# A change to a kernel

A Trainium2 kernel in Tile for eight cores. Each change is traced through the code before it is run; then its result is given, and at the end why.

## The inputs

From the reference program:

~~~python
kernel_name = 'mk_conv_seq_d1_conv_nchw256_4e88a3'
~~~

The reference program's inputs, by name, type and shape, before any split over the cores:

~~~text
x: bfloat16 [32, 256, 80, 80]
L0_conv_w1: bfloat16 [128, 256]
L0_conv_bn1_g: bfloat16 [128]
L0_conv_bn1_b: bfloat16 [128]
L0_conv_bn1_m: bfloat16 [128]
L0_conv_bn1_v: bfloat16 [128]
L0_conv_router_w: bfloat16 [4, 128]
L0_conv_router_b: bfloat16 [4]
L0_conv_ew: bfloat16 [4, 128, 128, 3, 3]
L0_conv_ebn_g: bfloat16 [4, 128]
L0_conv_ebn_b: bfloat16 [4, 128]
L0_conv_ebn_m: bfloat16 [4, 128]
L0_conv_ebn_v: bfloat16 [4, 128]
L0_conv_w3: bfloat16 [256, 128]
L0_conv_bn3_g: bfloat16 [256]
L0_conv_bn3_b: bfloat16 [256]
L0_conv_bn3_m: bfloat16 [256]
L0_conv_bn3_v: bfloat16 [256]
~~~

## The kernel

This version passes the check below.

~~~python
from concourse import bass, mybir
from concourse.libnrt import PhysicalAddress, get_dma_mask_from_physical, logical_to_physical_core_id
from concourse.masks import make_identity
BF = mybir.dt.bfloat16
F32 = mybir.dt.float32
ALU = mybir.AluOpType
ACTF = mybir.ActivationFunctionType
AX = mybir.AxisListType
NB = 4
T = 800
H2 = 400
TT = 100
NT = T // TT
NX = 8
ND = 6
UNITS = 33
AL = 2
E = 4
EPS = 0.001
P0 = "L0_conv_"
def input_shard_spec():
    return {}
def _pa(logical):
    return PhysicalAddress.from_phys(logical_to_physical_core_id(logical, 0))
def kernel(tc, ins, outs):
    nc = tc.nc
    out = outs[0]
    POOL = mybir.EngineType.Pool
    pid = nc.partition_id()
    is0 = pid == 0
    not0 = pid != 0
    oo = out[:].rearrange("b (h c) y x -> b c h (y x)", h=2)
    xx = ins["x"][:].rearrange("b (h c) y x -> b c h (y x)", h=2)
    with (
        tc.sbuf_pool(name="const", bufs=1) as cp,
        tc.sbuf_pool(name="slots", bufs=1) as sp,
        tc.sbuf_pool(name="xin", bufs=3) as xp,
        tc.sbuf_pool(name="work", bufs=2) as wp,
        tc.sbuf_pool(name="yes", bufs=5) as yp,
        tc.sbuf_pool(name="fin", bufs=3) as fp,
        tc.sbuf_pool(name="route", bufs=2) as rp,
        tc.psum_pool(name="mm", bufs=4) as pp,
    ):
        x0 = [sp.tile([128, 2 * H2], BF, name=f"x0{i}") for i in range(2)]
        xring = [sp.tile([128, 2 * T], BF, name=f"xr{i}") for i in range(NX)]
        slots = [sp.tile([128, 8, 2 * T], BF, name=f"slot{i}") for i in range(NB)]
        ident = cp.tile([128, 128], BF, name="ident")
        xgs, xis, parts, wds, yes, prs, pos, sos, fins = {}, {}, {}, {}, {}, {}, {}, {}, {}
        def place(u, r):
            return (0, r * T + u * H2, H2) if u < 2 else (u - 1, r * T, T)
        def ntok(u):
            return H2 if u < 2 else T
        def xtile(u):
            return x0[u][:] if u < 2 else xring[u % NX][:]
        def hv(ap, n):
            return ap[:, :2 * n].rearrange("p (h t) -> p h t", h=2)
        def jv(ap, n):
            return ap[:, :n].rearrange("p (j t) -> p j t", t=H2)
        def conv(u):
            n = ntok(u)
            nj = n // H2
            xt = hv(xtile(u), n)
            ps = pp.tile([128, 2, 512], F32, name="ps", tag="mm")
            for k in range(2):
                for j in range(nj):
                    nc.tensor.matmul(ps[:, j, :H2], lhsT=w1T[:, k, :], rhs=xt[:, k, j * H2:(j + 1) * H2], start=(k == 0), stop=(k == 1))
            xis[u] = xi = fp.tile([128, T], BF, name="xi")
            nc.scalar.activation(out=jv(xi, n), in_=ps[:, :nj, :H2], func=ACTF.Silu, scale=sc[:, 0:1], bias=sh[:, 0:1])
        def route_l(u):
            xi = xis[u]
            nt = ntok(u) // TT
            pl = pp.tile([128, NT, E], F32, name="pl", tag="mm")
            for t in range(nt):
                nc.tensor.matmul(pl[:TT, t, :], lhsT=xi[:, t * TT:(t + 1) * TT], rhs=rwT[:], start=True, stop=True)
            def small(name, *shape):
                return rp.tile([128, NT, *shape], F32, name=name)[:TT, :nt]
            L = small("L", E)
            nc.vector.tensor_tensor(out=L, in0=pl[:TT, :nt], in1=rbt[:TT, :nt], op=ALU.add)
            parts[u] = L, small("rank", E), small("mask", E), small("ml", E), rp.tile([128, NT], F32, name="s2")[:TT, :nt], small("d", E), small("gt", E, E), small("eq", E, E)
        def route_steps(u):
            L, rank, mask, ml, s2, d, gt, eq = parts[u]
            nt = ntok(u) // TT
            v = nc.vector
            lj = L.unsqueeze(2).to_broadcast([TT, nt, E, E])
            le = L.unsqueeze(3).to_broadcast([TT, nt, E, E])
            return [
                lambda: v.tensor_tensor(out=eq, in0=lj, in1=le, op=ALU.is_equal),
                lambda: v.tensor_tensor(out=gt, in0=lj, in1=le, op=ALU.is_gt),
                lambda: v.tensor_tensor(out=eq, in0=eq, in1=tri[:TT, :nt], op=ALU.mult),
                lambda: v.tensor_tensor(out=gt, in0=gt, in1=eq, op=ALU.add),
                lambda: v.tensor_reduce(out=rank, in_=gt, axis=AX.X, op=ALU.add),
                lambda: v.tensor_scalar(out=mask, in0=rank, scalar1=1.5, scalar2=None, op0=ALU.is_lt),
                lambda: v.tensor_tensor(out=ml, in0=mask, in1=L, op=ALU.mult),
                lambda: v.tensor_reduce(out=s2, in_=ml, axis=AX.X, op=ALU.add),
                lambda: v.scalar_tensor_tensor(out=d, in0=s2.unsqueeze(2).to_broadcast([TT, nt, E]), scalar=-0.5, in1=L, op0=ALU.mult, op1=ALU.add),
            ]
        def run(steps):
            for f in steps:
                f()
        def route_r(u):
            run(route_steps(u)[:5])
        def route_m(u):
            run(route_steps(u)[5:])
        def route_t(u):
            L, rank, mask, ml, s2, d, gt, eq = parts[u]
            nt = ntok(u) // TT
            nc.scalar.activation(out=d, in_=d, func=ACTF.Tanh)
            wds[u] = wd = rp.tile([128, NT, E], BF, name="wd")
            nc.vector.scalar_tensor_tensor(out=wd[:TT, :nt], in0=d, scalar=1.0, in1=mask, op0=ALU.add, op1=ALU.mult)
        def expert(u, e):
            xi, n = xis[u], ntok(u)
            nj = n // H2
            pe_ = pp.tile([128, 2, 512], F32, name="pe_", tag="mm")
            for j in range(nj):
                nc.tensor.matmul(pe_[:, j, :H2], lhsT=ewT[:, e, :], rhs=xi[:, j * H2:(j + 1) * H2], start=True, stop=True)
            yes[u, e] = ye = yp.tile([128, T], BF, name="ye")
            nc.scalar.activation(out=jv(ye, n), in_=pe_[:, :nj, :H2], func=ACTF.Silu, scale=sc[:, 1 + e:2 + e], bias=sh[:, 1 + e:2 + e])
        def weigh(u, e):
            if e == 0:
                prs[u] = wp.tile([128, E, T], BF, name="pr")
            wd, ye, pr, n = wds[u], yes[u, e], prs[u], ntok(u)
            pb = pp.tile([128, 2, 512], F32, name="pb", tag="mm")
            for t in range(n // TT):
                j, q = divmod(t, NT // 2)
                nc.tensor.matmul(pb[:, j, q * TT:(q + 1) * TT], lhsT=wd[:TT, t, e:e + 1].to_broadcast([TT, 128]), rhs=ident[:TT, :TT], start=True, stop=True)
            nc.vector.tensor_tensor(out=jv(pr[:, e, :], n), in0=pb[:, :n // H2, :H2], in1=jv(ye, n), op=ALU.mult)
        def proj(u, e):
            pr = prs[u]
            for h in range(2):
                if e == 0:
                    pos[u, h] = pp.tile([128, 2, 512], F32, name="po", tag="mm")
                for j in range(ntok(u) // H2):
                    nc.tensor.matmul(pos[u, h][:, j, :H2], lhsT=w3T[:, h, :], rhs=pr[:, e, j * H2:(j + 1) * H2], start=(e == 0), stop=(e == E - 1))
        def last_act(u):
            n = ntok(u)
            for h in range(2):
                sos[u, h] = so = wp.tile([128, T], BF, name="so")
                nc.scalar.activation(out=jv(so, n), in_=pos[u, h][:, :n // H2, :H2], func=ACTF.Silu, scale=sc[:, 5 + h:6 + h], bias=sh[:, 5 + h:6 + h])
        def add_steps(u):
            n = ntok(u)
            fins[u] = fp.tile([128, 2 * T], BF, name="fin")
            fin, xt = hv(fins[u], n), hv(xtile(u), n)
            return [
                lambda: nc.vector.tensor_tensor(out=fin[:, 0, :], in0=sos[u, 0][:, :n], in1=xt[:, 0, :], op=ALU.add),
                lambda: nc.vector.tensor_tensor(out=fin[:, 1, :], in0=sos[u, 1][:, :n], in1=xt[:, 1, :], op=ALU.add),
            ]
        def last_add(u):
            run(add_steps(u))
        def xsrc(u, r):
            b, c, n = place(u, r)
            return xx[b][:, :, c:c + n]
        def senders(u):
            h = 1 + (u + NX - NB) % 7
            order = [2, 4, 6, 1, 5, 3, 7]
            return order if u < 2 else [q for q in order if q != h] + [h]
        def send(u):
            s = u % NB
            n = ntok(u)
            slot, fin = slots[s], fins[u]
            helped = range(ND, UNITS)
            lx, sx = u + 6, u + NX - NB
            if lx in helped:
                xgs[lx] = xp.tile([128, 2 * T], BF, name="xg")
            for arm in tc.SwitchCoreId([POOL], n=128):
                r = arm.logical % 8
                base = arm.logical - r
                me = int(arm)
                if r == 0:
                    if NB <= u + AL < UNITS:
                        z = (u + AL) % NB
                        done = u + AL - NB
                        free = 0xFFFF
                        peers = []
                        for q in (4, 5, 6, 7, 1, 2, 3):
                            to = _pa(base + q)
                            bit = 1 << ((get_dma_mask_from_physical(me, to.phys) & free).bit_length() - 1)
                            free &= ~bit
                            peers.append((to, bit))
                        to, bit = peers[0]
                        cc.remote_sem_update(ack[z], pid=to.pnc, routing_id=to.rid, dma_engine_mask=bit, release=[slots[z][:]] + ([xtile(done)] if done >= 2 else []))
                        cc.remote_dma_fused([
                            bass.RemoteDMATransfer(dma_engine_mask=bit, srcs=[], dsts=[bass.Dst(None, rid=to.rid, pnc=to.pnc, write_sem=ack[z].sem)])
                            for to, bit in peers[1:]
                        ])
                    total = {q: bin(get_dma_mask_from_physical(_pa(base + q).phys, me)).count("1") for q in range(1, 8)}
                    for q in senders(u):
                        cc.wait_inc(recv[s * 7 + q - 1], total[q], acquire=[slot[:, q:q + 1, :2 * n]])
                    if sx in helped:
                        cc.wait_inc(xrecv[sx % NX], total[1 + sx % 7], acquire=[xtile(sx)])
                else:
                    to = _pa(base)
                    mask = get_dma_mask_from_physical(me, to.phys)
                    if u >= NB:
                        cc.wait_inc(ack[s], 1, block_collective=True)
                    cc.remote_dma(slot[:, r, :2 * n], fin[:, :2 * n], remote_sem=recv[s * 7 + r - 1], pid=to.pnc, routing_id=to.rid, dma_engine_mask=mask)
                    if sx in helped and r == 1 + sx % 7:
                        cc.remote_dma(xtile(sx), xgs[sx][:], remote_sem=xrecv[sx % NX], pid=to.pnc, routing_id=to.rid, dma_engine_mask=mask)
                    if lx in helped:
                        nc.gpsimd.dma_start(out=hv(xtile(lx), T), in_=xsrc(lx, r))
                        if r == 1 + lx % 7:
                            nc.gpsimd.dma_start(out=hv(xgs[lx], T), in_=xsrc(lx, 0))
            for r in [0] + senders(u):
                b, c, n = place(u, r)
                src = hv(fin[:] if r == 0 else slot[:, r], n)
                nc.sync.dma_start(out=oo[b][:, :, c:c + n], in_=src, cond=is0)
        vec1 = cp.tile([4, 128], BF, name="vec1")
        for i, n in ((2, "bn1_m"), (1, "bn1_b")):
            nc.gpsimd.dma_start(out=vec1[i:i + 1, :], in_=ins[P0 + n][:].unsqueeze(0))
        with tc.collective(replica_groups=[list(range(8))], shared_outs=[s[:] for s in slots] + [x[:] for x in xring], sems=8 * NB + NX) as cc:
            recv, ack, xrecv = cc.sems[:7 * NB], cc.sems[7 * NB:8 * NB], cc.sems[8 * NB:]
            def load(u):
                b, c, n = place(u, 0)
                nc.sync.dma_start(out=hv(xtile(u), n), in_=xx[b][:, :, bass.ds(pid * T + c, n)])
            w1r = cp.tile([128, 256], BF, name="w1r")
            vece = cp.tile([16, 128], BF, name="vece")
            vec3 = cp.tile([8, 128], BF, name="vec3")
            rwr = cp.tile([4, 128], BF, name="rwr")
            rbb = cp.tile([128, E], BF, name="rbb")
            ewr = cp.tile([128, E, 1152], BF, name="ewr")
            w3r = cp.tile([128, 2, 128], BF, name="w3r")
            w1T = cp.tile([128, 2, 128], BF, name="w1T")
            rwT = cp.tile([128, E], BF, name="rwT")
            ewT = cp.tile([128, E, 128], BF, name="ewT")
            w3T = cp.tile([128, 2, 128], BF, name="w3T")
            vt = cp.tile([128, 28], F32, name="vt")
            sc = cp.tile([128, 7], F32, name="sc")
            sh = cp.tile([128, 7], F32, name="sh")
            var = cp.tile([128, 7], F32, name="var")
            half = cp.tile([128, 7], F32, name="half")
            rbt = cp.tile([128, NT, E], F32, name="rbt")
            tri = cp.tile([128, NT, E, E], F32, name="tri")
            warm = cp.tile([128, 1], F32, name="warm")
            def tr(dst, src, n, m, act=False):
                ps = pp.tile([128, 128], BF, name="tps", tag="mm")
                nc.tensor.transpose(ps[:m, :n], src, ident[:n, :n])
                if act:
                    nc.scalar.copy(dst, ps[:m, :n])
                else:
                    nc.vector.tensor_copy(dst, ps[:m, :n])
            def tr2(dst, src):
                ps = pp.tile([128, 2, 128], BF, name="tps2", tag="mm")
                for i in range(2):
                    nc.tensor.transpose(ps[:, i, :], src[i], ident[:])
                nc.scalar.copy(dst, ps[:])
            def tr_ew(e):
                tr2(ewT[:, e:e + 2, :], [ewr[:, e + i, :].rearrange("o (c k) -> o c k", k=9)[:, :, 4] for i in range(2)])
            def scales_a(o, n, base):
                s = slice(o, o + n)
                nc.vector.tensor_scalar(out=var[:, s], in0=vt[:, base + 3 * n:base + 4 * n], scalar1=EPS, scalar2=None, op0=ALU.add)
                nc.gpsimd.tensor_tensor(out=var[:, s], in0=var[:, s], in1=half[:, s], op=ALU.pow)
            def scale_steps(o, n, base):
                s = slice(o, o + n)
                v = nc.vector
                return [
                    lambda: v.tensor_tensor(out=sc[:, s], in0=var[:, s], in1=vt[:, base:base + n], op=ALU.mult),
                    lambda: v.tensor_tensor(out=sh[:, s], in0=sc[:, s], in1=vt[:, base + 2 * n:base + 3 * n], op=ALU.mult),
                    lambda: v.tensor_tensor(out=sh[:, s], in0=vt[:, base + n:base + 2 * n], in1=sh[:, s], op=ALU.subtract),
                ]
            def spin(k):
                ps = pp.tile([128, 128], F32, name="spin", tag="mm")
                for _ in range(k):
                    nc.tensor.matmul(ps[:], lhsT=ident[:], rhs=ident[:], start=True, stop=True)
            ew = ins[P0 + "ew"][:]
            def load_ew(e):
                nc.sync.dma_start(out=ewr[:, e], in_=ew[e].rearrange("o c a b -> o (c a b)"))
            with tc.manual_schedule():
                load(0)
                for i, n in ((3, "bn1_v"), (0, "bn1_g")):
                    nc.scalar.dma_start(out=vec1[i:i + 1, :], in_=ins[P0 + n][:].unsqueeze(0))
                nc.scalar.dma_start(out=w1r[:], in_=ins[P0 + "w1"][:])
                nc.scalar.dma_start(out=ewr[:, 0], in_=ew[0].rearrange("o c a b -> o (c a b)"))
                make_identity(nc, ident[:])
                nc.gpsimd.dma_start(out=rwr[:], in_=ins[P0 + "router_w"][:])
                load_ew(1)
                for eng, i, n in ((nc.sync, 3, "ebn_v"), (nc.sync, 0, "ebn_g"), (nc.gpsimd, 2, "ebn_m"), (nc.gpsimd, 1, "ebn_b")):
                    eng.dma_start(out=vece[4 * i:4 * i + 4, :], in_=ins[P0 + n][:])
                nc.vector.memset(warm[:], 0.0)
                nc.scalar.activation(out=warm[:], in_=warm[:], func=ACTF.Silu)
                nc.sync.dma_start(out=rbb[:], in_=ins[P0 + "router_b"][:].unsqueeze(0).to_broadcast([128, E]))
                load_ew(2)
                load_ew(3)
                load(1)
                for i, n in enumerate(("bn3_g", "bn3_b", "bn3_m", "bn3_v")):
                    nc.sync.dma_start(out=vec3[2 * i:2 * i + 2, :], in_=ins[P0 + n][:].rearrange("(h c) -> h c", h=2))
                nc.sync.dma_start(out=w3r[:], in_=ins[P0 + "w3"][:].rearrange("(h o) c -> o h c", h=2))
                for u in range(2, ND):
                    load(u)
                nc.vector.memset(half[:], -0.5)
                nc.vector.memset(tri[:], 0.0)
                for e in range(1, E):
                    nc.vector.memset(tri[:, :, e, 0:e], 1.0)
                spin(14)
                tr(vt[:, 0:4], vec1[:], 4, 128)
                scales_a(0, 1, 0)
                tr2(w1T[:], [w1r[:, k * 128:(k + 1) * 128] for k in range(2)])
                run(scale_steps(0, 1, 0))
                conv(0)
                tr(rwT[:], rwr[:], 4, 128)
                nc.vector.tensor_copy(rbt[:], rbb[:].unsqueeze(1).to_broadcast([128, NT, E]))
                tr(vt[:, 4:20], vece[:], 16, 128)
                scales_a(1, 4, 4)
                spin(4)
                route_l(0)
                a, b = route_steps(0), scale_steps(1, 4, 4)
                run([a[0], a[1], a[2], b[0], a[3], b[1], a[4], b[2], a[5], a[6], a[7], a[8]])
                tr_ew(0)
                expert(0, 0)
                route_t(0)
                spin(4)
                expert(0, 1)
                tr_ew(2)
                weigh(0, 0)
                expert(0, 2)
                tr(vt[:, 20:28], vec3[:], 8, 128)
                weigh(0, 1)
                scales_a(5, 2, 20)
                tr2(w3T[:], [w3r[:, h, :] for h in range(2)])
                expert(0, 3)
                weigh(0, 2)
                run(scale_steps(5, 2, 20))
                nc.vector.tensor_scalar(out=sc[:, 5:7], in0=sc[:, 5:7], scalar1=0.5, scalar2=None, op0=ALU.mult)
                weigh(0, 3)
                conv(1)
                for e in range(E):
                    proj(0, e)
                last_act(0)
                route_l(1)
                a, b = route_steps(1), add_steps(0)
                run(a[:5] + [b[0], a[5], b[1]])
                for arm in tc.SwitchCoreId([POOL], n=128):
                    if arm.logical % 8 == 0:
                        cc.wait_entry_barrier(synchronizes=[k[:] for k in slots])
                send(0)
                run(a[6:])
                expert(1, 0)
                route_t(1)
                expert(1, 1)
                weigh(1, 0)
                expert(1, 2)
                weigh(1, 1)
                expert(1, 3)
                weigh(1, 2)
                conv(2)
                proj(1, 0)
                weigh(1, 3)
                for e in range(1, E):
                    proj(1, e)
                last_act(1)
                route_l(2)
                a, b = route_steps(2), add_steps(1)
                run(a[:5] + [b[0], a[5], b[1]])
                send(1)
                run(a[6:])
                expert(2, 0)
                route_t(2)
                expert(2, 1)
                weigh(2, 0)
                expert(2, 2)
                weigh(2, 1)
                expert(2, 3)
                weigh(2, 2)
                conv(3)
                proj(2, 0)
                weigh(2, 3)
                for e in range(1, E):
                    proj(2, e)
                last_act(2)
                route_l(3)
                a, b = route_steps(3), add_steps(2)
                run(a[:5] + [b[0], a[5], b[1]])
                send(2)
                run(a[6:])
                expert(3, 0)
                route_t(3)
                conv(4)
            with tc.manual_schedule(engines={mybir.EngineType.PE, mybir.EngineType.Activation, mybir.EngineType.DVE}):
                for u in range(3, UNITS):
                    more = u + 1 < UNITS
                    weigh(u, 0)
                    if u > 3:
                        last_add(u - 1)
                        send(u - 1)
                    expert(u, 1)
                    if more:
                        route_l(u + 1)
                    weigh(u, 1)
                    expert(u, 2)
                    weigh(u, 2)
                    if more:
                        route_r(u + 1)
                    expert(u, 3)
                    if u + 2 < UNITS:
                        conv(u + 2)
                    proj(u, 0)
                    weigh(u, 3)
                    if more:
                        expert(u + 1, 0)
                    for e in range(1, E):
                        proj(u, e)
                    if more:
                        route_m(u + 1)
                        route_t(u + 1)
                    last_act(u)
                last_add(UNITS - 1)
                send(UNITS - 1)
~~~

## The check

Each version is built for the chip and then run in the instruction-level simulator with its race detector on. The run must end, and the outputs must be finite and agree with the reference within bounds. A version can fail by a data race, a semaphore race, a deadlock, NaN or inf, wrong values, a read of memory that it has not written, or a refusal by the build. The simulator fills memory that was never written with NaN and refuses most reads of bytes that still belong to an earlier tile. Tile gives a tile its slot at its first write; tiles of one tag take their slots in the order in which the code first writes them, while other ready work may be reordered; a deadlock over slots is found when the kernel is built.

## Change 1, to the kernel above

~~~diff
--- before.py
+++ after.py
@@ -203,15 +203,14 @@
                 b, c, n = place(u, r)
                 src = hv(fin[:] if r == 0 else slot[:, r], n)
                 nc.sync.dma_start(out=oo[b][:, :, c:c + n], in_=src, cond=is0)
-        vec1 = cp.tile([4, 128], BF, name="vec1")
-        for i, n in ((2, "bn1_m"), (1, "bn1_b")):
-            nc.gpsimd.dma_start(out=vec1[i:i + 1, :], in_=ins[P0 + n][:].unsqueeze(0))
         with tc.collective(replica_groups=[list(range(8))], shared_outs=[s[:] for s in slots] + [x[:] for x in xring], sems=8 * NB + NX) as cc:
             recv, ack, xrecv = cc.sems[:7 * NB], cc.sems[7 * NB:8 * NB], cc.sems[8 * NB:]
             def load(u):
                 b, c, n = place(u, 0)
                 nc.sync.dma_start(out=hv(xtile(u), n), in_=xx[b][:, :, bass.ds(pid * T + c, n)])
             w1r = cp.tile([128, 256], BF, name="w1r")
+            vec1v = cp.tile([1, 128], BF, name="vec1v")
+            vec1 = cp.tile([3, 128], BF, name="vec1")
             vece = cp.tile([16, 128], BF, name="vece")
             vec3 = cp.tile([8, 128], BF, name="vec3")
             rwr = cp.tile([4, 128], BF, name="rwr")
@@ -237,13 +236,16 @@
                     nc.scalar.copy(dst, ps[:m, :n])
                 else:
                     nc.vector.tensor_copy(dst, ps[:m, :n])
-            def tr2(dst, src):
+            def tr2(dst, src, act=True):
                 ps = pp.tile([128, 2, 128], BF, name="tps2", tag="mm")
                 for i in range(2):
                     nc.tensor.transpose(ps[:, i, :], src[i], ident[:])
-                nc.scalar.copy(dst, ps[:])
+                if act:
+                    nc.scalar.copy(dst, ps[:])
+                else:
+                    nc.vector.tensor_copy(dst, ps[:])
             def tr_ew(e):
-                tr2(ewT[:, e:e + 2, :], [ewr[:, e + i, :].rearrange("o (c k) -> o c k", k=9)[:, :, 4] for i in range(2)])
+                tr(ewT[:, e, :], ewr[:, e, :].rearrange("o (c k) -> o c k", k=9)[:, :, 4], 128, 128, act=True)
             def scales_a(o, n, base):
                 s = slice(o, o + n)
                 nc.vector.tensor_scalar(out=var[:, s], in0=vt[:, base + 3 * n:base + 4 * n], scalar1=EPS, scalar2=None, op0=ALU.add)
@@ -264,22 +266,25 @@
             def load_ew(e):
                 nc.sync.dma_start(out=ewr[:, e], in_=ew[e].rearrange("o c a b -> o (c a b)"))
             with tc.manual_schedule():
+                row = lambda n: ins[P0 + n][:].unsqueeze(0)
+                nc.scalar.dma_start(out=vec1v[:], in_=row("bn1_v"))
+                nc.scalar.dma_start(out=w1r[:], in_=ins[P0 + "w1"][:])
+                nc.scalar.dma_start(out=vec1[0:1, :], in_=row("bn1_g"))
                 load(0)
-                for i, n in ((3, "bn1_v"), (0, "bn1_g")):
-                    nc.scalar.dma_start(out=vec1[i:i + 1, :], in_=ins[P0 + n][:].unsqueeze(0))
-                nc.scalar.dma_start(out=w1r[:], in_=ins[P0 + "w1"][:])
-                nc.scalar.dma_start(out=ewr[:, 0], in_=ew[0].rearrange("o c a b -> o (c a b)"))
+                nc.scalar.dma_start(out=vec1[2:3, :], in_=row("bn1_m"))
+                nc.scalar.dma_start(out=vec1[1:2, :], in_=row("bn1_b"))
                 make_identity(nc, ident[:])
                 nc.gpsimd.dma_start(out=rwr[:], in_=ins[P0 + "router_w"][:])
-                load_ew(1)
+                load(1)
                 for eng, i, n in ((nc.sync, 3, "ebn_v"), (nc.sync, 0, "ebn_g"), (nc.gpsimd, 2, "ebn_m"), (nc.gpsimd, 1, "ebn_b")):
                     eng.dma_start(out=vece[4 * i:4 * i + 4, :], in_=ins[P0 + n][:])
                 nc.vector.memset(warm[:], 0.0)
                 nc.scalar.activation(out=warm[:], in_=warm[:], func=ACTF.Silu)
+                load_ew(0)
+                load_ew(1)
                 nc.sync.dma_start(out=rbb[:], in_=ins[P0 + "router_b"][:].unsqueeze(0).to_broadcast([128, E]))
                 load_ew(2)
                 load_ew(3)
-                load(1)
                 for i, n in enumerate(("bn3_g", "bn3_b", "bn3_m", "bn3_v")):
                     nc.sync.dma_start(out=vec3[2 * i:2 * i + 2, :], in_=ins[P0 + n][:].rearrange("(h c) -> h c", h=2))
                 nc.sync.dma_start(out=w3r[:], in_=ins[P0 + "w3"][:].rearrange("(h o) c -> o h c", h=2))
@@ -289,53 +294,62 @@
                 nc.vector.memset(tri[:], 0.0)
                 for e in range(1, E):
                     nc.vector.memset(tri[:, :, e, 0:e], 1.0)
-                spin(14)
-                tr(vt[:, 0:4], vec1[:], 4, 128)
+                spin(6)
+                tr(vt[:, 3:4], vec1v[:], 1, 128)
                 scales_a(0, 1, 0)
                 tr2(w1T[:], [w1r[:, k * 128:(k + 1) * 128] for k in range(2)])
+                spin(6)
+                tr(vt[:, 0:3], vec1[:], 3, 128)
                 run(scale_steps(0, 1, 0))
                 conv(0)
                 tr(rwT[:], rwr[:], 4, 128)
                 nc.vector.tensor_copy(rbt[:], rbb[:].unsqueeze(1).to_broadcast([128, NT, E]))
                 tr(vt[:, 4:20], vece[:], 16, 128)
                 scales_a(1, 4, 4)
-                spin(4)
+                conv(1)
+                spin(2)
                 route_l(0)
-                a, b = route_steps(0), scale_steps(1, 4, 4)
-                run([a[0], a[1], a[2], b[0], a[3], b[1], a[4], b[2], a[5], a[6], a[7], a[8]])
+                a = route_steps(0)
+                run(a[:3])
+                route_l(1)
+                b = scale_steps(1, 4, 4)
                 tr_ew(0)
+                c = route_steps(1)
+                run([b[0], a[3], b[1], a[4], b[2], a[5], c[0], a[6], c[1], a[7], c[2], a[8], c[3]])
                 expert(0, 0)
+                tr_ew(1)
                 route_t(0)
-                spin(4)
+                run(c[4:6])
+                spin(2)
                 expert(0, 1)
+                weigh(0, 0)
+                run(c[6:])
                 tr_ew(2)
-                weigh(0, 0)
+                expert(1, 0)
+                route_t(1)
+                weigh(0, 1)
                 expert(0, 2)
                 tr(vt[:, 20:28], vec3[:], 8, 128)
-                weigh(0, 1)
                 scales_a(5, 2, 20)
-                tr2(w3T[:], [w3r[:, h, :] for h in range(2)])
+                tr_ew(3)
+                weigh(0, 2)
                 expert(0, 3)
-                weigh(0, 2)
+                tr2(w3T[:], [w3r[:, h, :] for h in range(2)], act=False)
                 run(scale_steps(5, 2, 20))
                 nc.vector.tensor_scalar(out=sc[:, 5:7], in0=sc[:, 5:7], scalar1=0.5, scalar2=None, op0=ALU.mult)
-                weigh(0, 3)
-                conv(1)
-                for e in range(E):
+                for e in range(3):
+                    if e == 1:
+                        weigh(0, 3)
                     proj(0, e)
+                expert(1, 1)
+                weigh(1, 0)
+                proj(0, 3)
                 last_act(0)
-                route_l(1)
-                a, b = route_steps(1), add_steps(0)
-                run(a[:5] + [b[0], a[5], b[1]])
+                last_add(0)
                 for arm in tc.SwitchCoreId([POOL], n=128):
                     if arm.logical % 8 == 0:
                         cc.wait_entry_barrier(synchronizes=[k[:] for k in slots])
                 send(0)
-                run(a[6:])
-                expert(1, 0)
-                route_t(1)
-                expert(1, 1)
-                weigh(1, 0)
                 expert(1, 2)
                 weigh(1, 1)
                 expert(1, 3)
~~~

### Trace

1. The diff in order.
   - The `vec1` [4,128] tile and its two gpsimd loads, placed before the collective, go. `vec1v` [1,128] and `vec1` [3,128] appear in pool `const`.
   - `tr2` gains `act`. `tr_ew(e)` now transposes one expert through `tr`, on PSUM tag "mm".
   - The loads are reordered: the bn1 rows and `w1r` go on the scalar queue, and `load(1)`, `load_ew(0)` and `load_ew(1)` on sync.
   - The prologue is reordered. `vt` column 3 is transposed alone, then columns 0:3. `conv(1)`, `route_l(1)`, `expert(1,0)`, `route_t(1)`, `expert(1,1)` and `weigh(1,0)` move ahead of `last_act(0)`.
   - `last_add(0)` replaces the interleaved add, and the old later copies of the unit 1 calls are removed.

2. bn1 rows. `vec1v` holds bn1_v, and `tr(vt[:, 3:4], vec1v[:], 1, 128)` puts it in column 3. `vec1` rows 0, 1 and 2 are filled with g, b and m, and `tr(vt[:, 0:3], vec1[:], 3, 128)` puts them in columns 0 to 2. `scales_a(0, 1, 0)` reads `vt[:, 3:4]`. `scale_steps(0, 1, 0)` reads g at 0, b at 1 and m at 2. All four columns have a writer before their reader, and `half` is memset earlier on DVE. The indices agree.

3. Do transposes with 1 and 3 columns write what is read? The output is bf16 in PSUM, `ps[:128, :1]` and `ps[:128, :3]`. The Trainium skill's PSUM page says that a 2-byte transpose writes slots in pairs and pairs an odd last one with zero. So column 1, respectively column 3, of that PSUM tile becomes zero. The tile is 128 columns wide and private, and the copy reads only `ps[:m, :n]`, so the zero is never read. The output starts on a 4-byte boundary, so the first elements land where addressed. Operands start at partition 0 with K = 1 or 3, and `ident[:n, :n]` matches. An extra builder rule on odd widths is not stated; this remains a small residue.

4. Expert weights. `tr_ew(0)` comes before `expert(0, 0)`, `tr_ew(1)` before `expert(0, 1)`, `tr_ew(2)` before `expert(0, 2)` and `tr_ew(3)` before `expert(0, 3)`. `expert(1, 0)` uses e = 0 and `expert(1, 1)` uses e = 1, both already written. Each source `ewr[:, e]` is loaded by `load_ew(0..3)`, so e = 0 has its load again on sync. `tr` with n = m = 128 writes [128,128] into `ewT[:, e, :]`. Every read has its writer.

5. Scales. `tr(vt[:, 4:20], ...)` and `scales_a(1, 4, 4)` come before `b = scale_steps(1, 4, 4)`. b[0], b[1] and b[2] all run before `expert(0, 0)` reads `sc[:, 1:2]`. `conv(1)` needs only column 0, which is done before `conv(0)`. Columns 5:7 are computed and halved before `last_act(0)`. `w3T` is copied by VectorE from PSUM to SBUF, a legal route, before `proj(0, 0)`.

6. Routing steps. For unit 0, a[0..2] run first, then a[3] to a[8] in order within the mixed list. For unit 1, c[0..3] run there, then c[4:6] and c[6:]. Thus `d` of unit 0 is complete before `route_t(0)`, and c[8] precedes `route_t(1)`. `route_l(1)` fills `parts[1]` before `route_steps(1)` is called. Nothing is skipped or repeated: the later `run(a[6:])` is removed along with the first five steps.

7. Pool `route`, bufs = 2. Units 0 and 1 now overlap: L(0) and L(1) live together, and `gt`, `eq` and the rest need at most two each. Unit 2 writes its first L in `route_l(2)`, after c[8]. `wd` of units 0 and 1 take two slots, and `wd` of unit 2 comes at `route_t(2)`, after `weigh(0, 3)` has released the first. Two slots suffice.

8. Pool `yes`, five slots. First writes run (0,0), (0,1), (1,0), (0,2), (0,3), (1,1), (1,2), (1,3). The sixth needs one released: `weigh(0, 0)` through `weigh(0, 3)` all precede `expert(1, 1)`. The eighth could need the slot of (1,0), which `weigh(1, 0)` has released. `pr` has two buffers, for units 0 and 1; `pr` of unit 2 follows all of `proj(0, ·)`. For `xi`, three buffers hold units 0, 1 and 2, and unit 3 follows `expert(0, 3)`.

9. PSUM tag "mm": four slots of up to 4096 bytes, or 2 banks each, 8 banks in all. The tight place is
   - `proj(0, 0)`: two `po` tiles, held until `last_act(0)`;
   - `weigh(0, 3)`: third slot, `pb`;
   - `expert(1, 1)`: fourth slot, `pe_`;
   - `weigh(1, 0)`: a fifth tile, before `proj(0, 3)`.

   Can the fifth get a slot? The DVE multiply of `weigh(0, 3)` releases `pb` and the activation of `expert(1, 1)` releases `pe_`; neither depends on `proj(0, 3)`. Slots are taken from a free pool, so the fifth tile takes one of these two. A strict ring would have demanded the first `po` and locked, but the allocator is described as a free pool. The steady loop reaches exactly four tiles there, so it does not settle the point itself.

10. Cross-engine order. Could the queues block each other? ScalarE runs conv 0, conv 1, the `tr_ew(0)` copy, expert (0,0), the `tr_ew(1)` copy, tanh 0, expert (0,1), the `tr_ew(2)` copy, expert (1,0), tanh 1. Tanh 1 waits on c[8], which DVE issues after the `weigh(0, 0)` multiply, needing expert (0,0) and `wd` 0, both earlier. Every dependency points backward in the one written order, and so do the releases in steps 7 to 9. No cycle appears.

11. The accumulation in `po`. Between `proj(0, 0)` and `proj(0, 3)`, `pb` and `pe_` matmuls with `start=True` clear bits in their own banks only. Each `po` spans two whole banks, one per j, and unit 0 uses j = 0 alone. The sums survive.

12. Send. `last_add(0)` creates `fins[0]` and writes both halves before `send(0)`; the `so` tiles are then free for `last_act(1)`. The entry barrier stays before `send(0)`, and no semaphore count changes. The removed gpsimd loads carried no wait that another buffer used.

13. Forecast: the change appears to hold. The riskiest new access is the fifth "mm" tile in `weigh(1, 0)`, closed by the release through `weigh(0, 3)`'s multiply and by free-pool allocation. The odd-width transposes are second, closed by the narrow read `ps[:m, :n]`.

Verdict before the run: it passes the check (chance of passing: 83 in 100).

### Result

The version passed the check.

## Why change 1 passed

A near version read memory that it had not written, or went out of bounds:

~~~text
concourse.bass_interp.WorkerFailure: Worker process crashed during simulation: 1 (exit code 1), 2 (exit code 1), 3 (exit code 1), 4 (exit code 1), 5 (exit code 1), 6 (exit code 1), 7 (exit code 1), 8 (exit code 1)
Worker 1 raised RuntimeError: Attempt to read data for sbuf tensor sh_158 (id: 36) accessed memory that's uninitialized
(The other workers' errors are in this exception's `raised`, and on stderr.)
~~~

From that version to this one:

~~~diff
--- before.py
+++ after.py
@@ -315,7 +315,7 @@
                 b = scale_steps(1, 4, 4)
                 tr_ew(0)
-                expert(0, 0)
                 c = route_steps(1)
                 run([b[0], a[3], b[1], a[4], b[2], a[5], c[0], a[6], c[1], a[7], c[2], a[8], c[3]])
+                expert(0, 0)
                 tr_ew(1)
                 route_t(0)
~~~

The place where this could most easily break is the batch-norm columns of expert 0. `expert(0, 0)` reads `scale=sc[:, 1:2]` and `bias=sh[:, 1:2]`. Columns 1 to 4 of both tiles are written only by `b = scale_steps(1, 4, 4)`: b[0] writes `sc`, then b[1] and b[2] write `sh`. All three sit inside the mixed `run([b[0], a[3], b[1], a[4], b[2], ...])`, and in this version `expert(0, 0)` follows that list.

The near version differs only in placing `expert(0, 0)` before the list. Its message says that data read from `sh_158` is "uninitialized" on worker 1, and that all eight workers crashed. That matches the bias read at columns 1:2; the message does not name the columns, but the moved call reads `sh` nowhere else. `run(scale_steps(0, 1, 0))` had written column 0 only.

The deciding rule comes from the code's order: Tile orders a read behind writes traced before it, so a read written ahead of its producer has nothing to wait for. The message confirms the effect.

The other risk, the fifth "mm" tile in `weigh(1, 0)` while two `po` tiles are held, is closed because the DVE multiply of `weigh(0, 3)` and the activation of `expert(1, 1)` each free a slot without needing `proj(0, 3)`.

On a chip. No chip run of this version is shown, and a pass in the simulator leaves that open.

The trace in hindsight. The forecast was right. Step 5 decided it: it placed b[0], b[1] and b[2] before the first read of column 1, the order that the near version breaks.

Step 6 is false in a detail, "removed along with the first five steps": the removed `run(a[:5] + [b[0], a[5], b[1]])` held six routing steps of unit 1. All nine steps of unit 1 still run once in the new order, so the finding stands. Step 1 is false in a detail too: `conv(1)` already stood ahead of `last_act(0)` before the change, and only moved earlier.

Step 13 ranked the fifth "mm" tile above the `sh` read, though the near run shows the latter is one line away.

The result settles two doubts for the build and simulator: the 1- and 3-column transposes in step 3, and the free-pool assumption in step 9.

To carry over. When a prologue is interleaved by hand, check for each activation that the steps writing its scale and bias columns stand before it in the written order; a column slice of a tile is not covered by writes to its other columns.
